# A change to a kernel

A Trainium2 kernel in Tile. Each change is traced through the code before it is run; then its result is given, and at the end why.

## The inputs

From the reference program:

~~~python
kernel_name = 'mk_gnn_resnorm_d4_gnn_r8_2e389d'
~~~

The reference program's inputs, by name, type and shape:

~~~text
x: float32 [12500, 32]
src: int32 [200000]
dst: int32 [200000]
edge_attr_10: float32 [200000, 10]
edge_attr_3: float32 [200000, 3]
edge_attr_5: float32 [200000, 5]
edge_weight: float32 [200000]
edge_weight1: float32 [200000, 1]
L0_gnn_W: float32 [6, 8, 8]
L1_gnn_lambda_max: float32 [1]
L1_gnn_cheb_W: float32 [96, 32]
L1_gnn_cheb_b: float32 [32]
L1_gnn_gat_W_src: float32 [32, 32]
L1_gnn_gat_b_src: float32 [32]
L1_gnn_gat_W_dst: float32 [32, 32]
L1_gnn_gat_b_dst: float32 [32]
L1_gnn_gat_attn: float32 [1, 32]
L2_gnn_W1: float32 [10, 16]
L2_gnn_W2: float32 [16, 896]
~~~

## The kernel

This version passes the check below. Parts that the changes do not touch are left out, as marked.

~~~python
import math
from contextlib import ExitStack, nullcontext
import concourse.bass as bass
import concourse.tile as tile
from concourse import mybir
from concourse.bass import ds
from concourse.masks import make_identity
from concourse._compat import with_exitstack
F32 = mybir.dt.float32
I32 = mybir.dt.int32
I16 = mybir.dt.int16
BF16 = mybir.dt.bfloat16
AF = mybir.ActivationFunctionType
ALU = mybir.AluOpType
AX = mybir.AxisListType
PSUM = bass.MemoryType.PSUM
DRAM = bass.MemoryType.DRAM
PE = mybir.EngineType.PE
DVE = mybir.EngineType.DVE
P = 128
N, E, D, M = 12500, 200000, 32, 8
NB = -(-N // P)
NP = NB * P
TAIL = N - (NB - 1) * P
U, GT = 4, 4
C = U * GT
NTICK = -(-E // (C * P))
NT = NTICK * C
NG = NTICK * GT
EP = NT * P
# ... lines 31 to 37 stand in the diff
F0 = 113
S3, S6, S10 = 1 / math.sqrt(3), 1 / math.sqrt(6), 1 / math.sqrt(10)
PW_S, PW_V = 0.17677669529663687, 0.25
INV_SQRT3, TANH_GAIN = 0.5773502691896258, 1.593
class Graph:
    def __init__(self, ctx, tc, a):
        nc = self.nc = tc.nc
        self.tc, self.a = tc, a
        const = ctx.enter_context(tc.tile_pool(name="const", bufs=1))
        self.ident = const.tile([P, P], F32, name="ident")
        make_identity(nc, self.ident)
        self.identb = const.tile([P, P], BF16, name="identb")
        nc.vector.tensor_copy(self.identb, self.ident)
        self.iota = const.tile([P, W * P], F32, name="iota")
        nc.gpsimd.iota(self.iota, pattern=[[1, W * P]], base=0, channel_multiplier=0,
                       allow_small_or_imprecise_dtypes=True)
        self.iotab = const.tile([P, W * P], BF16, name="iotab")
        nc.vector.tensor_copy(self.iotab, self.iota)
        self.pw = const.tile([P, W], F32, name="pw")
        nc.gpsimd.iota(self.pw, pattern=[[P, W]], base=0, channel_multiplier=1,
                       allow_small_or_imprecise_dtypes=True)
        self.dstf = const.tile([P, NG, U], F32, name="dstf")
        self.b0 = const.tile([P, NG], F32, name="b0")
        self.bcur = const.tile([P, NG], F32, name="bcur")
        self.bi = const.tile([1, NG], I32, name="bi")
        self.rel = const.tile([P, NG, U], F32, name="rel")
        self.relf = self.rel.rearrange("p g u -> p (g u)")
        rounds = const.tile([P, 1], I32, name="rounds")
        with tc.tile_pool(name="pre", bufs=1) as pre, \
                tc.tile_pool(name="preps", bufs=2, space=PSUM) as pps:
            dsti = pre.tile([P, NT], I32, name="dsti")
            nc.sync.dma_start(dsti, a["dst_col"])
            nc.vector.tensor_copy(self.dstf.rearrange("p g u -> p (g u)"), dsti)
            blk = pre.tile([P, NG, U], I32, name="blk")
            nc.vector.tensor_single_scalar(blk.rearrange("p g u -> p (g u)"), dsti, 7,
                                           op=ALU.arith_shift_right)
            mn = pre.tile([P, 2, NG], F32, name="mn")
            nc.vector.tensor_reduce(mn[:, 0, :], blk, AX.X, ALU.min)
            nc.vector.tensor_reduce(mn[:, 1, :], blk, AX.X, ALU.max)
            K = NG // 4
            mm = pre.tile([K, 8], F32, name="mm")
            for k in range(2):
                for c in range(4):
                    t = pps.tile([K, P], F32, name="t")
                    nc.tensor.transpose(t, mn[:, k, c * K:(c + 1) * K], self.ident)
                    nc.vector.tensor_reduce(mm[:, k * 4 + c:k * 4 + c + 1], t, AX.X,
                                            ALU.min if k == 0 else ALU.max)
            nc.vector.tensor_sub(mm[:, 4:8], mm[:, 4:8], mm[:, 0:4])
            span = pre.tile([P, NG], F32, name="span")
            for k, o in ((0, self.b0), (1, span)):
                bc = pps.tile([P, NG], F32, name="bc")
                for c in range(4):
                    nc.tensor.matmul(bc[:, c * K:(c + 1) * K],
                                     mm[:, k * 4 + c:k * 4 + c + 1].to_broadcast([K, P]),
                                     self.ident[:K, :K], start=True, stop=True)
                nc.vector.tensor_copy(o, bc)
            widest = pre.tile([P, 1], F32, name="widest")
            nc.vector.tensor_reduce(widest, span, AX.X, ALU.max)
            nc.vector.tensor_copy(rounds, widest)
            nc.vector.tensor_single_scalar(rounds, rounds, 1, op=ALU.arith_shift_right)
# ... lines 98 to 101 left out
    def over_edges(self, name, gathers, tiles, body, engines=(DVE,), before=None, dt=F32, unroll=2,
# ... lines 103 to 105 left out
        width, tdt = gathers[0].shape[1], gathers[0].dtype
        nc.vector.tensor_copy(self.bcur, self.b0)
        with tc.tile_pool(name=f"{name}_pipe", bufs=1) as pool, \
                tc.tile_pool(name=f"{name}_oh", bufs=ohbufs) as ohp, tc.For_i(0, self.rounds, 1):
            self.begin(self.bcur, before)
            nc.vector.tensor_scalar(self.bcur, self.bcur, float(W), float(NB), op0=ALU.add,
                                    op1=ALU.min)
            def load(pipe, s):
                idx = pipe.intermediate_tile([P, ng, C], I32, name="idx")
                nc.sync.dma_start(idx, a["ends"][ds(s, 1), :, 0:ng, :].rearrange("o p n c -> p (o n) c"))
                return idx
            def gather(pipe, s, idx):
                g = pipe.intermediate_tile([P, C, ng, width], tdt, name="g")
                for c in range(C):
                    for k, table in enumerate(gathers):
                        nc.gpsimd.indirect_dma_start(
                            out=g[:, c, k, :], out_offset=None, in_=table[:, :],
                            in_offset=bass.IndirectOffsetOnAxis(ap=idx[:, k, c:c + 1], axis=0))
                got = [g]
                for k, (shape, source) in enumerate(tiles):
                    t = pipe.intermediate_tile(shape, source(0).dtype, name=f"in{k}")
                    nc.sync.dma_start(t, source(s))
                    got.append(t)
# ... lines 129 to 137 left out
            tc.For_i_pipelined([load, gather, compute], 0, NTICK, 1, pool=pool, unroll=unroll,
                               staged_num_bufs=bufs)
    def begin(self, b, before=None):
        nc = self.nc
        nc.vector.tensor_copy(self.bi, b[0:1, :])
        nc.vector.scalar_tensor_tensor(
            self.rel, b[:, :, None].to_broadcast([P, NG, U]), -float(P), self.dstf,
# ... lines 145 to 147 left out
    def straight_on(self, name, table, tiles, steps, order, before=None, between=None, bufs=2):
        nc, tc, a = self.nc, self.tc, self.a
        with tc.tile_pool(name=f"{name}_ix", bufs=1) as one, \
                tc.tile_pool(name=f"{name}_rows", bufs=2) as rows:
            src = one.tile([P, NT], I32, name="src")
            nc.sync.dma_start(src, a["src_col"])
            self.begin(self.b0, before)
            state = {}
            for t in range(NTICK + len(steps)):
                if between is not None:
                    between.clear()
                for k in order:
                    if 0 <= t - 1 - k < NTICK:
                        state[t - 1 - k] = steps[k](t - 1 - k, *state[t - 1 - k])
                if t >= NTICK:
                    continue
                g = rows.tile([P, C, table.shape[1]], table.dtype, name="g", bufs=bufs)
                for c in range(C):
                    with tc.issue_after(between[c]) if between else nullcontext():
                        nc.gpsimd.indirect_dma_start(
                            out=g[:, c, :], out_offset=None, in_=table[:, :],
                            in_offset=bass.IndirectOffsetOnAxis(ap=src[:, t * C + c:t * C + c + 1],
                                                                axis=0))
                got = [g]
                for k, (shape, source, n) in enumerate(tiles):
                    i = rows.tile(shape, source(0).dtype, name=f"in{k}", bufs=n)
                    nc.sync.dma_start(i, source(t))
                    got.append(i)
                state[t] = got
    def block(self, k, after=(), engines=(DVE,)):
        with ExitStack() as stack:
            for i in after:
                stack.enter_context(self.tc.issue_after(i.ins))
            return self.nc.values_load(self.bi[0:1, ds(k, 1)], engines=engines, min_val=0, max_val=NB)
    def onehot(self, pool, k, dt):
        oh = pool.tile([P, U, W * P], dt, name="oh")
        for u in range(U):
            self.nc.vector.tensor_scalar(oh[:, u, :], self.iota if dt is F32 else self.iotab,
                                         self.relf[:, ds(k * U + u, 1)], None, op0=ALU.is_equal)
        return oh
    def add_to_nodes(self, psum, acc, b, oh, feat, width):
        nc = self.nc
        ps = psum.tile([P, W, width], F32, name="ps")
        for h in range(W):
            for u in range(U):
                nc.tensor.matmul(ps[:, h, :], oh[:, u, h * P:(h + 1) * P], feat(u),
                                 start=(u == 0), stop=(u == U - 1))
        to = acc[:, ds(b, W), 0:width]
        return nc.vector.tensor_tensor(to, to, ps, op=ALU.add)
class Counts:
    def __init__(self, ctx, tc, a, gr, dram):
        self.nc, self.tc, self.a, self.gr = tc.nc, tc, a, gr
        self.matrix = dram.tile([NP, 1 << PITCH], BF16, name="matrix")
        self.keyrow = dram.tile([NTICK, C * P], F32, name="keyrow")
        const = ctx.enter_context(tc.tile_pool(name="counts", bufs=1))
        self.flag = const.tile([1, 1], F32, name="flag")
        self.flagi = const.tile([1, 2], I32, name="flagi")
    def order(self, row16):
        nc, tc, a = self.nc, self.tc, self.a
        with tc.tile_pool(name="row", bufs=1) as rp, \
                tc.tile_pool(name="rowps", bufs=1, space=PSUM) as rps:
            dst = rp.tile([NTICK, C, P], I32, name="dst")
            nc.scalar.dma_start(dst.rearrange("s c e -> s (c e)"), a["dst_row"])
            src = rp.tile([NTICK, C, P], I32, name="src")
            nc.scalar.dma_start(src.rearrange("s c e -> s (c e)"), a["src_row"])
            r16 = rp.tile([NTICK, C * P], I16, name="r16")
            nc.vector.tensor_copy(r16, dst.rearrange("s c e -> s (c e)"))
            nc.scalar.dma_start(row16[:, :], r16)
            mn = rp.tile([NTICK, C], F32, name="mn")
# ... lines 217 to 250 stand in the diff
            one = rp.tile([NTICK, 1], F32, name="one")
            nc.vector.memset(one, 1.0)
            ps = rps.tile([1, 1], F32, name="ps")
            nc.tensor.matmul(ps, sums, one, start=True, stop=True)
            nc.vector.tensor_tensor(self.flag, self.gr.rounds_tile, ps, op=ALU.add)
            nc.vector.tensor_scalar(self.flag, self.flag, 1.0, None, op0=ALU.is_equal)
            nc.vector.tensor_copy(self.flagi[:, 0:1], self.flag)
    def simple(self):
        return self.nc.values_load(self.flagi[0:1, 0:1], min_val=0, max_val=1)
    def clear(self, s, zero):
# ... lines 261 to 346 stand in the diff
def split3(nc, pool, name, y, shape, y3=None):
    *outer, n = shape
    if y3 is None:
        y3 = pool.tile([P, *outer, 3, n], BF16, name=f"{name}3")
    r = pool.tile([P, *outer, n], F32, name=f"{name}r")
    nc.scalar.copy(y3[:, :, 0, :], y)
    nc.vector.tensor_tensor(r, y, y3[:, :, 0, :], op=ALU.subtract)
    nc.scalar.copy(y3[:, :, 1, :], r)
    nc.vector.tensor_tensor(y3[:, :, 2, :], r, y3[:, :, 1, :], op=ALU.subtract)
    return y3
def layernorm(tc, x, add):
    nc = tc.nc
    with tc.tile_pool(name="ln", bufs=1) as pool:
        y = pool.tile([P, NB, D], F32, name="y")
        sq = pool.tile([P, NB, D], F32, name="sq")
        m = pool.tile([P, NB], F32, name="m")
        v = pool.tile([P, NB], F32, name="v")
        nc.vector.tensor_add(y, x, add)
        nc.vector.tensor_reduce(m, y, AX.X, ALU.add)
        nc.vector.tensor_scalar(m, m, -1.0 / D, None, op0=ALU.mult)
        nc.vector.tensor_tensor(y, y, m[:, :, None].to_broadcast([P, NB, D]), op=ALU.add)
        nc.scalar.activation(sq, y, AF.Square)
        nc.vector.tensor_reduce(v, sq, AX.X, ALU.add)
        nc.vector.tensor_scalar(v, v, 1.0 / D, EPS, op0=ALU.mult, op1=ALU.add)
        nc.scalar.activation(v, v, AF.Sqrt)
        nc.vector.reciprocal(v, v)
        nc.vector.tensor_tensor(x, y, v[:, :, None].to_broadcast([P, NB, D]), op=ALU.mult)
def store_table(nc, table, x):
    if len(x.shape) == 4:
        x = x.rearrange("p b k d -> p b (k d)")
    to = table.rearrange("(b p) d -> p b d", p=P)
    h = NB // 2
    nc.sync.dma_start(to[:, :h, :], x[:, :h, :])
    nc.scalar.dma_start(to[:, h:, :], x[:, h:, :])
@with_exitstack
def kernel_body(ctx: ExitStack, tc: tile.TileContext, a: dict, out: bass.AP):
    nc = tc.nc
    gr = Graph(ctx, tc, a)
    ident = gr.ident
    node = ctx.enter_context(tc.tile_pool(name="node", bufs=1))
    dram = ctx.enter_context(tc.tile_pool(name="tables", bufs=1, space=DRAM))
    tables = [dram.tile([NP, D], F32, name=f"table{k}") for k in range(2)]
    tables3 = [dram.tile([NP, 3 * D], BF16, name=f"table3_{k}") for k in range(5)]
    row16 = dram.tile([NTICK, C * P], I16, name="row16")
    normal = dram.tile([P, NT * 4], F32, name="normal")
    counts = Counts(ctx, tc, a, gr, dram)
    counts.order(row16)
    x = node.tile([P, NB, D], F32, name="x")
    nc.vector.memset(x[:, NB - 1, :], 0.0)
    half = NB // 2
    for lo, hi in ((0, half), (half, NB - 1)):
        nc.scalar.dma_start(x[:, lo:hi, :],
                            a["x"][lo * P:hi * P, :].rearrange("(b p) d -> p b d", p=P))
    nc.scalar.dma_start(x[:TAIL, NB - 1, :], a["x"][(NB - 1) * P:N, :])
    deg = node.tile([P, NB], F32, name="deg")
    dinv = node.tile([P, NB], F32, name="dinv")
    with tc.tile_pool(name="l0a", bufs=1) as outer:
        acc = outer.tile([P, NB, D + 1], F32, name="acc")
        with tc.tile_pool(name="l0", bufs=1) as one, tc.tile_pool(name="l0w", bufs=2) as work:
# ... lines 406 to 412 left out
            with tc.tile_pool(name="l0ps", bufs=4, space=PSUM) as psum:
                done = []
                zero = one.tile([P, DC], BF16, name="zero")
                nc.vector.memset(zero, 0.0)
                def body(s, gx, sh, block, onehot):
                    counts.clear(s, zero)
# ... lines 419 to 430 left out
                    def cols(t, lo, n):
                        return t[:, :, lo:lo + n][:, :, :, None].to_broadcast([P, C, n, M])
                    def view(lo):
                        return ft[:, :, lo:lo + 3 * M].rearrange("p c (k m) -> p c k m", m=M)
                    prod(ft[:, :, 0:D], gx, sh[:, :, 0:1].to_broadcast([P, C, D]))
                    prod(view(32), f0[:, :, None, :].to_broadcast([P, C, 3, M]), cols(s1, 0, 3))
                    t3 = work.tile([P, C, M, 3], F32, name="t3")
                    prod(t3.rearrange("p c m j -> p c j m"), fx[:, :, 0:3, :], cols(s1, 0, 3))
                    nc.vector.tensor_reduce(ft[:, :, 56:64], t3, AX.X, ALU.add)
# ... lines 440 to 443 left out
                    nc.vector.tensor_tensor(view(64), ta, tb, op=ALU.subtract)
                    a9 = work.tile([P, C, 9], F32, name="a9")
                    for lo, step, k in ((1, 2, 1), (2, 4, 0), (5, 2, 3)):
                        nc.scalar.copy(a9[:, :, lo:lo + step + 1:step],
                                       sh[:, :, 4 + k:5 + k].to_broadcast([P, C, 2]))
                    nc.scalar.mul(a9[:, :, 4:5], sh[:, :, 6:7], 2 * S3)
                    for at, op in ((0, ALU.subtract), (8, ALU.add)):
                        nc.vector.scalar_tensor_tensor(a9[:, :, at:at + 1], sh[:, :, 6:7], -S3,
                                                       sh[:, :, 8:9], op0=ALU.mult, op1=op)
                    tc_ = work.tile([P, C, 3, M], F32, name="tc")
                    for j in range(3):
                        o = (ta, tb, tc_)[j]
                        prod(o, fx[:, :, j:j + 1, :].to_broadcast([P, C, 3, M]), cols(a9, 3 * j, 3))
                    nc.vector.tensor_tensor(ta, ta, tb, op=ALU.add)
                    nc.vector.tensor_tensor(view(88), ta, tc_, op=ALU.add)
                    for q in range(GT):
                        b, oh = block(q), onehot(q)
                        ps = psum.tile([F0, W * P], F32, name="psT")
                        for u in range(U):
                            nc.tensor.matmul(ps, ft[:, q * U + u, :], oh[:, u, :], start=(u == 0),
                                             stop=(u == U - 1))
                        to = accT[:, ds(b * P, W * P)]
                        done.append(nc.vector.tensor_tensor(to, to, ps, op=ALU.add))
                def sh(s):
                    return a["sh"][ds(s, 1)].rearrange("o p c k -> p (o c) k")
                with tc.If(counts.simple() > 0) as way:
                    done.clear()
                    with tc.tile_pool(name="l0oh", bufs=3) as ohp:
                        gr.straight_on("l0", a["x"], [([P, C, 9], sh, 4)], [lambda s, g, t: body(
                            s, g, t, lambda q: gr.block(s * GT + q, done[-LA:][:1]),
                            lambda q: gr.onehot(ohp, s * GT + q, F32))], (0,), bufs=4)
                with way.Else():
                    gr.over_edges("l0", [a["x"]], [([P, C, 9], sh)],
                                  lambda s, g, rest, block, onehot: body(s, g[:, :, 0, :], rest[0],
                                                                         block, onehot))
            with tc.tile_pool(name="l0ps2", bufs=2, space=PSUM) as psum:
                per = 14
                for b in range(0, NB, per):
                    ps = psum.tile([P, per, D + 1], F32, name="pn")
                    for k in range(per):
                        nc.tensor.matmul(ps[:, k, :], accT[:, (b + k) * P:(b + k + 1) * P], wbig,
                                         start=True, stop=True)
                    nc.scalar.copy(acc[:, b:b + per, :], ps)
# ... lines 487 to 490 left out
    counts.build()
    stack = node.tile([3 * D, D], F32, name="stack")
    nc.vector.tensor_tensor(stack, ident[:3 * D, 0:D], ident[:3 * D, D:2 * D], op=ALU.add)
    nc.vector.tensor_tensor(stack, stack, ident[:3 * D, 2 * D:3 * D], op=ALU.add)
    def sums(name, table, y3, t):
        with tc.If(counts.good > 0) as way:
            with tc.tile_pool(name=f"{name}f", bufs=1) as one, \
                    tc.tile_pool(name=f"{name}g", bufs=4) as rows, \
                    tc.tile_pool(name=f"{name}m", bufs=4) as mats, \
                    tc.tile_pool(name=f"{name}o", bufs=3) as ohp, \
                    tc.tile_pool(name=f"{name}d", bufs=1, space=PSUM) as psd, \
                    tc.tile_pool(name=f"{name}p", bufs=2, space=PSUM) as psum:
                src = one.tile([P, (NTICK - ST) * C], I32, name="src")
                nc.sync.dma_start(src, a["src_col"][:, ST * C:])
                nc.vector.tensor_copy(gr.bi, gr.b0[0:1, :])
                nc.vector.scalar_tensor_tensor(
                    gr.rel, gr.b0[:, :, None].to_broadcast([P, NG, U]), -float(P), gr.dstf,
                    op0=ALU.mult, op1=ALU.add)
                acc = one.tile([P, NBW - BF, 3 * D], F32, name="acc")
# ... lines 510 to 513 left out
                units = [(h, b) for h in range(DC // CH) for b in range(NB)]
                banks = []
                def dense(h, b):
# ... lines 517 to 519 left out
                    (nc.sync, nc.scalar)[b % 2].dma_start(
                        m, counts.matrix[b * P:(b + 1) * P, h * CH:(h + 1) * CH])
# ... lines 522 to 529 left out
                    for k in range(0, CH // P, per):
                        pt = psum.tile([P, per, D], F32, name="pt", tag="ps")
# ... lines 532 to 536 left out
                for s in range(ST, NTICK):
                    g = rows.tile([P, C, 3 * D], BF16, name="g")
                    for c in range(C):
                        at = (s - ST) * C + c
                        nc.gpsimd.indirect_dma_start(
                            out=g[:, c, :], out_offset=None, in_=table[:, :],
                            in_offset=bass.IndirectOffsetOnAxis(ap=src[:, at:at + 1], axis=0))
                    until = len(units) * (s - ST + 1) // (NTICK - ST)
# ... lines 545 to 547 left out
                    for q in range(GT):
                        k = s * GT + q
                        with tc.issue_after(ends[-LA].ins) if len(ends) >= LA else nullcontext():
                            b = nc.values_load(gr.bi[0:1, k:k + 1], engines=(DVE,), min_val=BF,
                                               max_val=NB)
                        oh = ohp.tile([P, U, W * P], BF16, name="oh")
                        for u in range(U):
                            nc.vector.tensor_scalar(oh[:, u, :], gr.iotab, gr.rel[:, k, u:u + 1], None,
                                                    op0=ALU.is_equal)
                        ends.append(gr.add_to_nodes(psum, acc, b - BF, oh,
# ... lines 558 to 561 left out
                e = DC // P
                nc.vector.tensor_copy(t[:, e:, :], acc[:, e - BF:NB - BF, 0:D])
                nc.vector.tensor_tensor(t[:, BF:e, :], t[:, BF:e, :], acc[:, 0:e - BF, 0:D], op=ALU.add)
        with way.Else():
            with tc.tile_pool(name=f"{name}s", bufs=1) as one, \
                    tc.tile_pool(name=f"{name}ps", bufs=4, space=PSUM) as psum:
                acc3 = one.tile([P, NBW, 3 * D], F32, name="acc3")
                def body(s, g, rest, block, onehot):
                    for q in range(GT):
                        gr.add_to_nodes(psum, acc3, block(q), onehot(q),
                                        lambda u: g[:, q * U + u, 0, :], 3 * D)
                nc.vector.memset(acc3, 0.0)
                gr.over_edges(name, [table], [], body, dt=BF16, unroll=4)
                nc.vector.tensor_tensor(t, acc3[:, 0:NB, 0:D], acc3[:, 0:NB, D:2 * D], op=ALU.add)
                nc.vector.tensor_tensor(t, t, acc3[:, 0:NB, 2 * D:], op=ALU.add)
    with tc.tile_pool(name="l1", bufs=1) as one, ExitStack() as after:
# ... lines 578 to 584 left out
        nc.sync.dma_start(bch, a["cheb_b"][None, :].to_broadcast([P, D]))
        bsd = one.tile([P, 2, D], F32, name="bsd")
        nc.sync.dma_start(bsd[:, 0, :], a["gat_b_src"][None, :].to_broadcast([P, D]))
        nc.sync.dma_start(bsd[:, 1, :], a["gat_b_dst"][None, :].to_broadcast([P, D]))
        attn = one.tile([P, D], F32, name="attn")
        nc.sync.dma_start(attn, a["gat_attn"].to_broadcast([P, D]))
        lam = one.tile([P, 1], F32, name="lam")
        nc.sync.dma_start(lam, a["lambda_max"][None, :].to_broadcast([P, 1]))
# ... lines 593 to 597 left out
        with tc.tile_pool(name="cheb", bufs=1) as cp:
            X = cp.tile([P, NB, 3 * D], F32, name="X")
            t = cp.tile([P, NB, D], F32, name="t")
            y3 = cp.tile([P, NB, 3, D], BF16, name="y3")
            dinv_b = dinv[:, :, None].to_broadcast([P, NB, D])
            for layer in range(2):
                nc.scalar.copy(X[:, :, 0:D], x if layer == 0 else h)
                for k in range(2):
                    xk = X[:, :, k * D:(k + 1) * D]
                    xn = X[:, :, (k + 1) * D:(k + 2) * D]
                    nc.vector.tensor_tensor(t, xk, dinv_b, op=ALU.mult)
                    table = tables3[2 * layer + k]
                    with tc.tile_pool(name=f"sp{layer}{k}", bufs=1) as sp:
                        store_table(nc, table, split3(nc, sp, "y", t, (NB, D), y3))
# ... lines 612 to 616 left out
                    if k == 1:
                        nc.vector.tensor_tensor(xn, xn, X[:, :, 0:D], op=ALU.subtract)
                with tc.tile_pool(name=f"mm{layer}", bufs=3) as work, \
                        tc.tile_pool(name=f"mmps{layer}", bufs=2, space=PSUM) as psum:
                    for b in range(0, NB, 4):
                        n = min(4, NB - b)
                        pt = psum.tile([3 * D, 4, P], F32, name="pt")
                        for k in range(n):
                            nc.tensor.transpose(pt[:, k, :], X[:, b + k, :], ident)
# ... lines 626 to 630 left out
                        nc.vector.tensor_tensor(h[:, b:b + n, :], po[:, :n, :],
                                                bch[:, None, :].to_broadcast([P, n, D]), op=ALU.add)
                    nc.vector.scalar_tensor_tensor(h, h, 0.01, h, op0=ALU.mult, op1=ALU.max)
        att = after.enter_context(tc.tile_pool(name="att", bufs=1))
        fd3 = att.tile([P, NBW, 3, D], BF16, name="fd3")
        nc.vector.memset(fd3[:, NB:, :, :], 0.0)
        with tc.tile_pool(name="gmm", bufs=3) as work, \
                tc.tile_pool(name="gmmps", bufs=2, space=PSUM) as psum:
            fs = work.tile([P, NB, D], F32, name="fs", bufs=1)
            fd = work.tile([P, NB, D], F32, name="fd", bufs=1)
            for b in range(0, NB, 4):
                n = min(4, NB - b)
                pt = psum.tile([D, 4, P], F32, name="pt")
                for k in range(n):
                    nc.tensor.transpose(pt[:, k, :], h[:, b + k, :], ident)
# ... lines 646 to 651 left out
                for k, o in ((0, fs), (1, fd)):
                    nc.vector.tensor_tensor(o[:, b:b + n, :], po[:, :n, k, :],
                                            bsd[:, k:k + 1, :].to_broadcast([P, n, D]), op=ALU.add)
            store_table(nc, tables[0], fs)
            split3(nc, work, "fd", fd, (NB, D), fd3[:, 0:NB])
        mx = att.tile([P, NBW], F32, name="mx")
        nc.vector.memset(mx, LOW)
        acc3 = att.tile([P, NBW, 3 * (D + 1)], F32, name="acc3")
        nc.vector.memset(acc3, 0.0)
        ncol = att.tile([P, NG, W], F32, name="ncol")
        ncolf = ncol.rearrange("p g w -> p (g w)")
        sel = att.tile([3 * C, C, P], BF16, name="sel")
        with tc.tile_pool(name="selp", bufs=1) as sp:
            m = sp.tile([3 * C, C], F32, name="m")
            nc.vector.tensor_tensor(m, ident[:3 * C, 0:C], ident[:3 * C, C:2 * C], op=ALU.add)
            nc.vector.tensor_tensor(m, m, ident[:3 * C, 2 * C:3 * C], op=ALU.add)
            nc.vector.tensor_copy(sel, m[:, :, None].to_broadcast([3 * C, C, P]))
        def before(bcur):
            for w in range(W):
                nc.vector.tensor_scalar(ncol[:, :, w], bcur, float(P), gr.pw[:, w:w + 1],
                                        op0=ALU.mult, op1=ALU.add)
        def attend(name, over, deep):
            with tc.tile_pool(name=f"{name}w", bufs=2) as work, \
                    tc.tile_pool(name=f"{name}o", bufs=deep) as keep, \
                    tc.tile_pool(name=f"{name}pr", bufs=2, space=PSUM) as psr, \
                    tc.tile_pool(name=f"{name}pp", bufs=1, space=PSUM) as psp:
                last = []
                def prep(s, gx, row):
                    oht = keep.tile([P, GT, W, U * P], BF16, name="oht")
                    pf = work.tile([P, C, 3, D], F32, name="pf", bufs=1)
                    for q in range(GT):
                        for w in range(W):
                            i = nc.vector.tensor_scalar(
                                oht[:, q, w, :], row[:, q * U * P:(q + 1) * U * P],
                                ncolf[:, ds((s * GT + q) * W + w, 1)], None, op0=ALU.is_equal)
                        b = gr.block(s * GT + q, [i, *last], (PE,))
                        ps = psp.tile([P, U, 3 * D], F32, name="pf")
                        for u in range(U):
                            for w in range(W):
                                i = nc.tensor.matmul(
                                    ps[:, u, :], oht[:, q, w, u * P:(u + 1) * P],
                                    fd3[:, ds(b + w, 1)].rearrange("p o k d -> p (o k d)"),
                                    start=(w == 0), stop=(w == W - 1))
                        last[:] = [i] if isinstance(s, int) or q < GT - 1 else []
                        nc.scalar.copy(pf[:, q * U:(q + 1) * U],
                                       ps.rearrange("p u (k d) -> p u k d", k=3))
# ... lines 698 to 702 left out
                    nc.vector.tensor_tensor(z, z, attn[:, None, :].to_broadcast([P, C, D]), op=ALU.mult)
                    lg = keep.tile([P, 1, C], F32, name="lg")
                    nc.vector.tensor_reduce(lg[:, 0, :], z, AX.X, ALU.add)
                    l3 = split3(nc, work, "l", lg, (1, C))
                    pt = psp.tile([3 * C, P], BF16, name="pt")
                    nc.tensor.transpose(pt, l3.rearrange("p o k c -> p (o k c)"), gr.identb)
# ... lines 709 to 711 left out
                def main(s, gx, oht, lg, lt):
                    mo = work.tile([P, GT * W, 1], F32, name="mo")
                    mw = work.tile([P, GT * W, 1], F32, name="mw")
                    for q in range(GT):
# ... lines 716 to 721 left out
                        b = gr.block(s * GT + q, [i])
                        here = mx[:, ds(b, W)]
# ... lines 724 to 732 left out
                def post(s, gx, oht, lg, mo, mw):
                    nc.vector.tensor_tensor(mo, mo, mw, op=ALU.subtract)
# ... lines 735 to 743 left out
                    nc.vector.tensor_reduce(lm, pm, AX.X, ALU.add)
                    nc.vector.tensor_tensor(lm, lg[:, 0, :], lm, op=ALU.subtract)
# ... lines 746 to 748 left out
                    i = nc.vector.tensor_tensor(ft[:, :, 0:D], gx,
                                                ft[:, :, D:D + 1].to_broadcast([P, C, D]), op=ALU.mult)
                    f3 = split3(nc, work, "ft", ft, (C, D + 1))
                    for q in range(GT):
                        po = psp.tile([P, U, W * P], BF16, name="po")
                        for u in range(U):
                            for w in range(W):
                                nc.tensor.transpose(po[:, u, w * P:(w + 1) * P],
                                                    oht[:, q, w, u * P:(u + 1) * P], gr.identb)
                        oh = work.tile([P, U, W * P], BF16, name="oh")
                        nc.scalar.copy(oh, po)
                        b = gr.block(s * GT + q, [i])
                        ps = psp.tile([P, W, 3 * (D + 1)], F32, name="ps", bufs=2)
# ... lines 762 to 766 left out
                        for w in range(W):
                            to = acc3[:, ds(b + w, 1), :].rearrange("p o f -> p (o f)")
# ... lines 769 to 792 left out
    with tc.tile_pool(name="l2a", bufs=1) as outer:
        acc3 = outer.tile([P, NBW, 3 * D], F32, name="acc3")
        nc.vector.memset(acc3, 0.0)
        with tc.tile_pool(name="l2", bufs=1) as one:
# ... lines 797 to 804 left out
            with tc.tile_pool(name="w2p", bufs=1) as wp:
# ... lines 806 to 826 left out
            with tc.tile_pool(name="nv", bufs=1) as np_:
# ... lines 828 to 848 left out
            def gated(name, over):
                with tc.tile_pool(name=f"{name}w", bufs=2) as work, \
                        tc.tile_pool(name=f"{name}v", bufs=1) as work1, \
                        tc.tile_pool(name=f"{name}oh", bufs=2 * GT) as ohp, \
                        tc.tile_pool(name=f"{name}pw", bufs=2, space=PSUM) as psw, \
                        tc.tile_pool(name=f"{name}pp", bufs=1, space=PSUM) as psp:
                    products, last = [], []
                    def prep(s, g, row, emb, n):
# ... lines 857 to 859 left out
                        for q in range(GT):
# ... lines 861 to 867 left out
                            ps = psp.tile([P, U, 3 * D], F32, name="pd")
# ... lines 869 to 874 left out
                            at = (q % 2) * U
# ... lines 876 to 997 left out
    with tc.tile_pool(name="l3s", bufs=1) as one:
        t = one.tile([P, NB, D], F32, name="t")
        y3 = one.tile([P, NB, 3, D], BF16, name="y3")
        with tc.tile_pool(name="sp3", bufs=1) as sp:
# ... lines 1002 to 1006 left out
def _layout(i):
    import numpy as np
    def edges(v, pad):
# ... lines 1010 to 1015 left out
    src, dst = edges(i["src"], 0), edges(i["dst"], NP - 1)
# ... lines 1017 to 1024 left out
        for lo, c in ((32, 2), (64, 4), (88, 5)):
# ... lines 1026 to 1078 left out
~~~

## The check

Each version is built for the chip and then run in the instruction-level simulator with its race detector on. The run must end, and the outputs must be finite and agree with the reference within bounds. A version can fail by a data race, a semaphore race, a deadlock, NaN or inf, wrong values, a read of memory that it has not written, or a refusal by the build. The simulator fills memory that was never written with NaN and refuses most reads of bytes that still belong to an earlier tile. Tile gives a tile its slot at its first write; tiles of one tag take their slots in the order in which the code first writes them, while other ready work may be reordered; a deadlock over slots is found when the kernel is built.

## Change 1, to the kernel above

~~~diff
--- before.py
+++ after.py
@@ -31,7 +31,8 @@
 W = 2
 NBW = NB + W
 ST, DC, CH, PITCH, BF = 68, 6144, 3072, 13, 46
-KT = 17
+SA, KT = 10, 16
+KEY = 512
 LA = 8
 LOW = -1.0e30
 EPS = 1e-5
@@ -217,34 +218,46 @@
             mx = rp.tile([NTICK, C], F32, name="mx")
             nc.vector.tensor_reduce(mn, dst, AX.X, ALU.min)
             nc.vector.tensor_reduce(mx, dst, AX.X, ALU.max)
-            gm = rp.tile([NTICK, GT], F32, name="gm")
-            nc.vector.tensor_reduce(gm, mn.rearrange("s (q u) -> s q u", u=U), AX.X, ALU.min)
-            gi = rp.tile([NTICK, GT], I32, name="gi")
-            nc.vector.tensor_copy(gi, gm)
-            nc.vector.tensor_single_scalar(gi, gi, 7, op=ALU.arith_shift_right)
-            nc.vector.tensor_scalar(gm, gi, float(P), None, op0=ALU.mult)
-            key = rp.tile([NTICK, GT, U * P], F32, name="key")
-            nc.vector.tensor_tensor(key, dst.rearrange("s (q u) e -> s q (u e)", u=U),
-                                    gm[:, :, None].to_broadcast([NTICK, GT, U * P]), op=ALU.subtract)
-            nc.vector.scalar_tensor_tensor(key, src.rearrange("s (q u) e -> s q (u e)", u=U),
-                                           float(W * P), key, op0=ALU.mult, op1=ALU.add)
-            nc.scalar.dma_start(self.keyrow[:, :], key.rearrange("s q e -> s (q e)"))
-            nx = rp.tile([NTICK, C], F32, name="nx")
+            key = rp.tile([NTICK, C * P], I32, name="key")
+            nc.vector.tensor_single_scalar(key, dst.rearrange("s c e -> s (c e)"), KEY - 1,
+                                           op=ALU.bitwise_and)
+            keyf = rp.tile([NTICK, C * P], F32, name="keyf")
+            nc.vector.scalar_tensor_tensor(keyf, src.rearrange("s c e -> s (c e)"), float(KEY), key,
+                                           op0=ALU.mult, op1=ALU.add)
+            nc.scalar.dma_start(self.keyrow[:, :], keyf)
+            nx = rp.tile([NTICK, 2 * C], F32, name="nx")
             nc.vector.memset(nx, 1.0e9)
-            nc.sync.dma_start(nx[0:NTICK - 1, :], mn[1:NTICK, :])
-            early = rp.tile([NTICK, 2], F32, name="early")
-            nc.gpsimd.iota(early[:, 0:1], pattern=[[0, 1]], base=0, channel_multiplier=1,
+            nc.vector.tensor_copy(nx[:, 0:C], mn)
+            nc.sync.dma_start(nx[0:NTICK - 1, C:], mn[1:NTICK, :])
+            mxn = rp.tile([NTICK, C], F32, name="mxn")
+            nc.vector.memset(mxn, 0.0)
+            nc.vector.tensor_copy(mxn[:, 0:C - 1], mx[:, 1:C])
+            nc.scalar.dma_start(mxn[0:NTICK - 1, C - 1:C], mx[1:NTICK, 0:1])
+            tick = rp.tile([NTICK, 1], F32, name="tick")
+            nc.gpsimd.iota(tick, pattern=[[0, 1]], base=0, channel_multiplier=1,
                            allow_small_or_imprecise_dtypes=True)
-            nc.vector.tensor_scalar(early[:, 1:2], early[:, 0:1], float(ST), None, op0=ALU.is_ge)
-            nc.vector.tensor_scalar(early[:, 0:1], early[:, 0:1], float(ST), None, op0=ALU.is_lt)
-            bad = rp.tile([NTICK, 4, C], F32, name="bad")
-            nc.vector.tensor_tensor(bad[:, 0, 0:C - 1], mx[:, 0:C - 1], mn[:, 1:C], op=ALU.is_gt)
-            nc.vector.tensor_tensor(bad[:, 0, C - 1:C], mx[:, C - 1:C], nx[:, 0:1], op=ALU.is_gt)
-            nc.vector.tensor_tensor(bad[:, 1, :], mx, nx, op=ALU.is_ge)
-            nc.vector.tensor_scalar(bad[:, 1, :], bad[:, 1, :], early[:, 0:1], None, op0=ALU.mult)
-            nc.vector.tensor_scalar(bad[:, 2, :], mx, float(DC), early[:, 0:1], op0=ALU.is_ge,
+            of = rp.tile([NTICK, 5], F32, name="of")
+            nc.vector.tensor_scalar(of[:, 0:1], tick, float(SA), None, op0=ALU.is_lt)
+            nc.vector.tensor_scalar(of[:, 1:2], tick, float(ST), None, op0=ALU.is_lt)
+            nc.vector.tensor_tensor(of[:, 2:3], of[:, 1:2], of[:, 0:1], op=ALU.subtract)
+            nc.vector.tensor_scalar(of[:, 3:4], tick, float(ST), None, op0=ALU.is_ge)
+            nc.vector.tensor_scalar(of[:, 4:5], tick, float(SA - 1), of[:, 2:3], op0=ALU.is_equal,
+                                    op1=ALU.add)
+            bad = rp.tile([NTICK, 6, C], F32, name="bad")
+            nc.vector.tensor_tensor(bad[:, 0, :], mx, nx[:, 1:C + 1], op=ALU.is_gt)
+            nc.vector.tensor_tensor(bad[:, 1, :], mx, nx[:, C:], op=ALU.is_ge)
+            nc.vector.tensor_scalar(bad[:, 1, :], bad[:, 1, :], of[:, 0:1], None, op0=ALU.mult)
+            nc.vector.tensor_tensor(bad[:, 2, :], mx, nx[:, 2:C + 2], op=ALU.is_ge)
+            nc.vector.tensor_scalar(bad[:, 2, 0:C - 1], bad[:, 2, 0:C - 1], of[:, 2:3], None,
+                                    op0=ALU.mult)
+            nc.vector.tensor_scalar(bad[:, 2, C - 1:C], bad[:, 2, C - 1:C], of[:, 4:5], None,
+                                    op0=ALU.mult)
+            nc.vector.tensor_scalar(bad[:, 3, :], mx, float(DC), of[:, 1:2], op0=ALU.is_ge,
                                     op1=ALU.mult)
-            nc.vector.tensor_scalar(bad[:, 3, :], mn, float(BF * P), early[:, 1:2], op0=ALU.is_lt,
+            nc.vector.tensor_scalar(bad[:, 4, :], mn, float(BF * P), of[:, 3:4], op0=ALU.is_lt,
+                                    op1=ALU.mult)
+            nc.vector.tensor_tensor(mxn, mxn, mn, op=ALU.subtract)
+            nc.vector.tensor_scalar(bad[:, 5, :], mxn, float(KEY), of[:, 1:2], op0=ALU.is_ge,
                                     op1=ALU.mult)
             sums = rp.tile([NTICK, 1], F32, name="sums")
             nc.vector.tensor_reduce(sums, bad.rearrange("s k c -> s (k c)"), AX.X, ALU.add)
@@ -261,86 +274,123 @@
         self.nc.scalar.dma_start(self.matrix[ds(s * P, P), 0:DC], zero)
     def build(self):
         nc, tc, a, gr = self.nc, self.tc, self.a, self.gr
+        T0, T1 = SA * C, ST * C
         with tc.tile_pool(name="cnt", bufs=1) as one, tc.tile_pool(name="cntw", bufs=2) as work, \
                 tc.tile_pool(name="cntps", bufs=1, space=PSUM) as psum:
-            val = one.tile([P, C, ST], BF16, name="val")
+            val = one.tile([P, T1], BF16, name="val")
             nc.vector.memset(val, 0.0)
             with tc.If(self.simple() > 0):
-                src = one.tile([P, NT], I32, name="src")
-                nc.sync.dma_start(src, a["src_col"])
-                dst = one.tile([P, NT], I32, name="dst")
-                nc.scalar.dma_start(dst, a["dst_col"])
-                key = one.tile([P, NT], F32, name="key")
-                nc.vector.scalar_tensor_tensor(
-                    key.rearrange("p (g u) -> p g u", u=U), gr.b0[:, :, None].to_broadcast([P, NG, U]),
-                    -float(P), gr.dstf, op0=ALU.mult, op1=ALU.add)
-                nc.vector.scalar_tensor_tensor(key, src, float(W * P), key, op0=ALU.mult, op1=ALU.add)
-                nc.vector.tensor_single_scalar(src, src, PITCH, op=ALU.logical_shift_left)
-                nc.vector.tensor_tensor(src, src, dst, op=ALU.bitwise_or)
-                spare = one.tile([P, -(-ST // 32), 32], I32, name="spare")
-                nc.gpsimd.iota(spare, pattern=[[-(1 << PITCH) // P, -(-ST // 32)], [1, 32]],
+                src = one.tile([P, T1], I32, name="src")
+                nc.sync.dma_start(src, a["src_col"][:, 0:T1])
+                dst = one.tile([P, T1], I32, name="dst")
+                nc.scalar.dma_start(dst, a["dst_col"][:, 0:T1])
+                key = one.tile([P, T1], F32, name="key")
+                low = one.tile([P, T1], I32, name="low")
+                nc.vector.tensor_single_scalar(low, dst, KEY - 1, op=ALU.bitwise_and)
+                nc.vector.scalar_tensor_tensor(key, src, float(KEY), low, op0=ALU.mult, op1=ALU.add)
+                at = one.tile([P, T1], I32, name="at")
+                nc.vector.tensor_single_scalar(at, src, PITCH, op=ALU.logical_shift_left)
+                nc.vector.tensor_tensor(at, at, dst, op=ALU.bitwise_or)
+                spare = one.tile([P, 16, KT], I32, name="spare")
+                nc.gpsimd.iota(spare, pattern=[[-(1 << PITCH) // P, 16], [1, KT]],
                                base=((NP - 1) << PITCH) // P, channel_multiplier=0)
                 lane = one.tile([P, 1], I32, name="lane")
                 nc.gpsimd.iota(lane, pattern=[[0, 1]], base=0, channel_multiplier=1)
-                spare = spare.rearrange("p r j -> p (r j)")
                 nc.vector.tensor_single_scalar(spare, spare, 7, op=ALU.logical_shift_left)
-                nc.vector.tensor_tensor(spare, spare, lane.to_broadcast(spare.shape), op=ALU.bitwise_or)
-                for c in range(C):
-                    to = src.rearrange("p (s c) -> p c s", c=C)[:, c, 0:ST]
-                    nc.vector.tensor_tensor(to, to, spare[:, 0:ST], op=ALU.bitwise_xor)
+                nc.vector.tensor_tensor(spare, spare, lane[:, :, None].to_broadcast([P, 16, KT]),
+                                        op=ALU.bitwise_or)
+                MANY = 512
                 wgt = one.tile([P, P], F32, name="wgt")
                 nc.gpsimd.iota(wgt, pattern=[[1, P]], base=0, channel_multiplier=-1,
                                allow_small_or_imprecise_dtypes=True)
-                nc.vector.tensor_scalar(wgt, wgt, 0.0, 255.0, op0=ALU.is_lt, op1=ALU.mult)
+                nc.vector.tensor_scalar(wgt, wgt, 0.0, float(MANY - 1), op0=ALU.is_lt, op1=ALU.mult)
                 wgtb = one.tile([P, P], BF16, name="wgtb")
-                nc.vector.tensor_scalar(wgtb, wgt, 1.0, None, op0=ALU.add)
-                idx = one.tile([P, C, ST], I32, name="idx")
+                nc.vector.tensor_scalar(wgtb, wgt, 1.0, float(MANY), op0=ALU.add, op1=ALU.min)
+                idx = one.tile([P, T1], I32, name="idx")
                 flat = self.matrix.rearrange("n (d o) -> (n d) o", o=1)
+                keys = self.keyrow.rearrange("s e -> (s e)")[None]
+                def place(eq, others, tiles, sp):
+                    k = eq.shape[1]
+                    nc.vector.tensor_tensor(eq[:, :, 0], eq[:, :, 0],
+                                            wgtb[:, None, :].to_broadcast([P, k, P]), op=ALU.mult)
+                    n = work.tile([P, k], F32, name=f"n{others}")
+                    nc.vector.tensor_reduce(n, eq[:, :, 0:1 + others].rearrange("p k o e -> p k (o e)"),
+                                            AX.X, ALU.add)
+                    if others:
+                        seen = work.tile([P, k], F32, name="seen")
+                        nc.vector.tensor_reduce(seen, eq[:, :, 2], AX.X, ALU.add)
+                        nc.vector.scalar_tensor_tensor(n, seen, float(MANY), n, op0=ALU.mult, op1=ALU.add)
+                    nc.vector.scalar_tensor_tensor(tiles(val), n, float(MANY), n, op0=ALU.is_lt,
+                                                   op1=ALU.mult)
+                    first = work.tile([P, k], I32, name=f"first{others}")
+                    nc.vector.tensor_scalar(first, n, float(MANY), -1.0, op0=ALU.is_lt, op1=ALU.mult)
+                    to = work.tile([P, k], I32, name=f"to{others}")
+                    nc.vector.tensor_tensor(to, tiles(at), sp, op=ALU.bitwise_xor)
+                    nc.vector.tensor_tensor(to, to, first, op=ALU.bitwise_and)
+                    nc.vector.tensor_tensor(tiles(idx), to, sp, op=ALU.bitwise_xor)
+                def scatter(t, **kw):
+                    i = nc.gpsimd.indirect_dma_start(
+                        out=flat, out_offset=bass.IndirectOffsetOnAxis(ap=idx[:, t:t + 1], axis=0),
+                        in_=val[:, t:t + 1], in_offset=None, **kw).ins
+                    tc.stamp_issue_order_token(i, "counts")
+                    tc.declare_no_dep(i, group="written", reason="other places")
+                    return i
                 last = []
-                for c in range(C):
-                    now = []
-                    for s in range(0, ST, KT):
-                        row = work.tile([P, KT, P], F32, name="row")
-                        nc.sync.dma_start(row, self.keyrow.rearrange("s (c e) -> s c e", e=P)
-                                          [s:s + KT, c, :][None].to_broadcast([P, KT, P]))
-                        own = key.rearrange("p (s c) -> p s c", c=C)[:, s:s + KT, c:c + 1]
-                        eq = work.tile([P, KT, P], BF16, name="eq")
-                        nc.vector.tensor_tensor(eq, row, own.to_broadcast([P, KT, P]), op=ALU.is_equal)
-                        nc.vector.tensor_tensor(eq, eq, wgtb[:, None, :].to_broadcast([P, KT, P]),
-                                                op=ALU.mult)
-                        n = work.tile([P, KT], F32, name="n")
-                        nc.vector.tensor_reduce(n, eq, AX.X, ALU.add)
-                        nc.vector.scalar_tensor_tensor(val[:, c, s:s + KT], n, 256.0, n, op0=ALU.is_lt,
-                                                       op1=ALU.mult)
-                        first = work.tile([P, KT], I32, name="first")
-                        nc.vector.tensor_scalar(first, n, 256.0, -1.0, op0=ALU.is_lt, op1=ALU.mult)
-                        nc.vector.tensor_tensor(
-                            first, first, src.rearrange("p (s c) -> p c s", c=C)[:, c, s:s + KT],
-                            op=ALU.bitwise_and)
-                        nc.vector.tensor_tensor(idx[:, c, s:s + KT], first, spare[:, s:s + KT],
-                                                op=ALU.bitwise_xor)
-                        for j in range(s, s + KT):
-                            i = nc.gpsimd.indirect_dma_start(
-                                out=flat, out_offset=bass.IndirectOffsetOnAxis(
-                                    ap=idx[:, c, j:j + 1], axis=0),
-                                in_=val[:, c, j:j + 1], in_offset=None, compute_op=ALU.add).ins
-                            tc.stamp_issue_order_token(i, "counts")
-                            tc.declare_no_dep(i, group=f"counts{c}", reason="other places")
-                            tc.add_to_no_dep_group(f"counts{c}", i)
-                            if not now:
-                                for e in last:
-                                    tc.add_manual_dep(i, e.name, mybir.DependencyInfo(
-                                        mybir.DependencyClass.Sync, mybir.DependencyReason.DATA),
-                                        reason="a node's edges may be in the next tile")
-                            now.append(i)
+                for b in range((T1 - T0) // KT):
+                    t = T0 + b * KT
+                    row = work.tile([P, KT + 2, P], F32, name="row")
+                    lo, hi = int(t == T0), KT + 2 - (t + KT == T1)
+                    nc.sync.dma_start(row[:, lo:hi].rearrange("p k e -> p (k e)"),
+                                      keys[:, (t - 1 + lo) * P:(t - 1 + hi) * P]
+                                      .to_broadcast([P, (hi - lo) * P]))
+                    for o in range(0, lo):
+                        nc.vector.memset(row[:, o, :], -1.0)
+                    for o in range(hi, KT + 2):
+                        nc.vector.memset(row[:, o, :], -1.0)
+                    eq = work.tile([P, KT, 3, P], BF16, name="eq")
+                    for o, k in ((1, 0), (2, 1), (0, 2)):
+                        nc.vector.tensor_tensor(eq[:, :, k], row[:, o:o + KT], key[:, t:t + KT, None]
+                                                .to_broadcast([P, KT, P]), op=ALU.is_equal)
+                    place(eq, 1, lambda v: v[:, t:t + KT], spare[:, b % 8])
+                    for k in range(KT):
+                        i = scatter(t + k)
+                        tc.declare_no_dep(i, group="added", reason="other places")
+                        if t + k > T0:
+                            tc.add_to_no_dep_group("written", i)
+                        else:
+                            last = [i]
+                    if b % 3 or b // 3 >= C:
+                        continue
+                    c, now = b // 3, []
+                    row = work.tile([P, SA, P], F32, name="early")
+                    nc.scalar.dma_start(row, self.keyrow.rearrange("s (c e) -> s c e", e=P)
+                                        [0:SA, c, :][None].to_broadcast([P, SA, P]))
+                    eq = work.tile([P, SA, 1, P], BF16, name="eqe")
+                    nc.vector.tensor_tensor(eq[:, :, 0], row, key[:, c:T0:C, None]
+                                            .to_broadcast([P, SA, P]), op=ALU.is_equal)
+                    place(eq, 0, lambda v: v[:, c:T0:C], spare[:, 8 + c % 8, 0:SA])
+                    for t in range(c, T0, C):
+                        i = scatter(t, compute_op=ALU.add)
+                        tc.declare_no_dep(i, group=f"added{c}", reason="other places")
+                        tc.add_to_no_dep_group(f"added{c}", i)
+                        tc.add_to_no_dep_group("added", i)
+                        if not now:
+                            for e in last:
+                                tc.add_manual_dep(i, e.name, mybir.DependencyInfo(
+                                    mybir.DependencyClass.Sync, mybir.DependencyReason.DATA),
+                                    reason="a node's edges may be in the next tile")
+                        now.append(i)
                     last = now
-            most = one.tile([P, 1], F32, name="most")
-            nc.vector.tensor_reduce(most, val.rearrange("p c s -> p (c s)"), AX.X, ALU.max)
+            most = one.tile([P, 2], F32, name="most")
+            nc.vector.tensor_reduce(most[:, 0:1], val[:, 0:T0], AX.X, ALU.max)
+            nc.vector.tensor_reduce(most[:, 1:2], val[:, T0:T1], AX.X, ALU.max)
+            nc.vector.scalar_tensor_tensor(most[:, 0:1], most[:, 0:1], float(C), most[:, 1:2],
+                                           op0=ALU.mult, op1=ALU.max)
             ps = psum.tile([1, P], F32, name="ps")
-            nc.tensor.transpose(ps, most, gr.ident)
+            nc.tensor.transpose(ps, most[:, 0:1], gr.ident)
             m = one.tile([1, 1], F32, name="m")
             nc.vector.tensor_reduce(m, ps, AX.X, ALU.max)
-            nc.vector.tensor_scalar(m, m, 16.0, None, op0=ALU.is_le)
+            nc.vector.tensor_scalar(m, m, 256.0, None, op0=ALU.is_le)
             nc.vector.tensor_tensor(self.flag, self.flag, m, op=ALU.mult)
             nc.vector.tensor_copy(self.flagi[:, 1:2], self.flag)
             self.good = nc.values_load(self.flagi[0:1, 1:2], min_val=0, max_val=1)
~~~

### Trace

1. The diff in order.
- Constants: `SA, KT = 10, 16` and `KEY = 512` replace `KT = 17`.
- `order`: `key` becomes I32, a new `keyf` goes to `keyrow`, `nx` grows to 2*C columns, `mxn`, `tick` and `of` are new, and `bad` has six rows.
- `build` set-up: `val` and `idx` become [P, T1], `src`/`dst`/`key` shrink to T1 columns, `low` and `at` are new, `spare` becomes [P, 16, KT], and the weight becomes 512.
- `build` loop: `place`, `scatter`, 58 batches of plain scatters, and 16 interleaved groups of accumulating scatters.
- Tail: `most` has two columns, with limit 256.

2. Counts. NTICK = 98, C = 16, T0 = 160, T1 = 1088. The difference 928 divided by 16 is exactly 58 batches. The early groups run at b = 0, 3, ..., 45, which gives c = 0..15, so all 160 early tiles are scattered (10 per group).

3. Are all bytes in `order` written before they are read? `nx` is memset, columns 0..15 are copied from `mn`, and rows 0..96 of columns 16..31 come from `mn[1:NTICK, :]`; row 97 keeps 1e9. The slices `nx[:, 1:C + 1]` and `nx[:, 2:C + 2]` end at columns 17 and 18 of 32. `mxn` is memset, then copied, then its last column is loaded. In `bad`, row 2 is written in full before its two partial scalings, and the other five rows are written whole. `of` gets columns 0, 1, 2, 3, 4 in dependency order. Nothing is left unwritten.

4. Is the key exact and unambiguous? The largest key is at most 12499*512 + 511 = 6,399,999, below 2^24, so fp32 holds it. Only the low nine bits of dst survive, so neighbouring tiles must span fewer than 512 nodes. `bad[:, 5, :]` tests the next tile's max minus this tile's min against KEY for ticks below ST. Since `bad[:, 0, :]` forces tile order, the previous-tile comparison is covered as well.

5. Weights. `wgt` holds e - p; where that is negative, `wgtb` is 511 + 1 = 512, elsewhere 1. Both are exact in bf16. A lane with an earlier equal key in its own tile gets n >= 512, hence val 0 and first 0. A first lane gets first = -1, and `((at ^ sp) & first) ^ sp` yields `at`; otherwise it yields `sp`. The Trainium skill states that bit-vector ops are exact on the 32-bit lane.

6. Middle batch, b = 20: t = 480, row holds tiles 479..496. Slot k=0 uses row offset 1 (own), k=1 offset 2 (next), k=2 offset 0 (previous). The sum over `0:1 + others` covers own and next; `seen` covers previous and multiplies by 512. A pair in tiles t and t+1 is therefore written once from t and diverted at t+1. Can it also lie in t+2? `bad[:, 2, :]` forbids mx >= the min two tiles on, for ticks 10..67. Plain overwriting is thus right.

7. Ends. For b = 0, lo = 1: slot 0 gets -1.0 and the DMA starts at tile 160. For b = 57, t = 1072, hi = 17: slot 17 gets -1.0. Tile 1088 belongs to the sparse path from ST on, so its counts must not be folded in. Keys are nonnegative, so -1.0 never matches. All 18 slots are written in each case.

8. The seam: tile 159 is added, tile 160 is written. Could an add land before the write? Tile 160 stays out of group "written", so an add keeps its ordinary dependency; in addition `last = [i]` gives the first add of group 0 a Sync edge on it. Later groups chain through `last`. Could an early tile share a node with 161? `of[:, 4:5]` is 1 at tick 9, so for tile 159 mx < mn of tile 161; order across tiles extends that to every earlier tile. The no-dependency declaration against tiles 161 onward is therefore true for real places.

9. Within one add group the tiles are 16 apart, and `bad[:, 1, :]` compares mx with the next tick's same column for ticks 0..9. Their places are disjoint. Only the first of a group carries the edges; later ones follow on the same queue under the issue token, after that wait has been met.

10. Spare cells. Row is 12543 - r with r = 0..15, hence 12528..12543, above every real node (12500); column is j*128 + lane, at most 15*128 + 127 = 2047. Within one DMA the lanes differ, so no index repeats. Plain batches use r = b % 8, early ones r = 8 + c % 8; the latter are chained.

11. Can batch b and b + 8 write the same spare cell unordered? Both are in "written", so no data edge joins them. For b up to 42, two add groups lie between, and the later waits on the earlier one's DMAs, ten of them over the eight software DMA processors. That reaches earlier scatters only if a processor's count covers its predecessors. For b = 43..49 against 51..57 no such pair lies between. The distance is at least 128 DMAs on one queue, and the Trainium skill warns that queue order is not completion order. Both writers store 0, so the value cannot differ. Whether the ticks on the shared processors order them is not settled by printed lines; this is a residual risk.

12. Operands. `tensor_scalar` with an immediate and a [P,1] pointer appeared before in this function. Views such as `eq[:, :, 0:2]` merge (strides 128 and 1). The scatter keeps the [P,1] offset form, and accumulation remains on gpsimd as the Trainium skill requires. The lambdas over t and c are called at once, before t is rebound.

13. Space. The work pool holds per slot 9216 + 12288 + 5120 + 2560 bytes, about 29 KiB, doubled 58 KiB. The `cnt` pool is about 32 KiB. The graph constants and node tiles add a few tens of KiB, far below 208 KiB.

14. Tail. Early counts times 16, or late counts, must be at most 256, where bf16 is exact; a failure sets the flag to 0 and takes the Else path. `val` is memset outside the If, so the reduction is defined in both cases.

15. Weighing. The seam, the pair counting and the coverage all close. The riskiest access is the reuse of spare cells by plain scatters; its value is harmless, and `spare[:, b % 8]` keeps reuse 128 DMAs apart. The forecast is a pass, with a data race as the main alternative.

Verdict before the run: it passes the check (chance of passing: 69 in 100).

### Result

The version passed the check. It also gave the right result on a Trainium2 chip.

## Why change 1 passed

A near version failed with a data race:

~~~text
RaceCondition: Single-core race (core 0)
WRITE(matrix_167) without proper synchronization with prior op WRITE(matrix_167) that updates DMASW2_49 to 3152, but this WRITE only waited on DMASW2_49 >= 3136. Both are SDMA packets (numbered per (queue, engine) ring, over the whole run, in the order their producers registered them): prior is packet #1570 on SWDGE queue 0 (qPoolDynamic) engine 15; current is packet #1571 on SWDGE queue 0 (qPoolDynamic) engine 3: different SDMA engines of one queue, and nothing but a waited semaphore orders packets across engines. Remedy: wait the earlier DMA's semaphore before issuing the later one, or keep  [cut]
[cut]
~~~

From that version to this one:

~~~diff
--- before.py
+++ after.py
@@ -315,5 +315,10 @@
                                             wgtb[:, None, :].to_broadcast([P, k, P]), op=ALU.mult)
                     n = work.tile([P, k], F32, name=f"n{others}")
-                    nc.vector.tensor_reduce(n, eq.rearrange("p k o e -> p k (o e)"), AX.X, ALU.add)
+                    nc.vector.tensor_reduce(n, eq[:, :, 0:1 + others].rearrange("p k o e -> p k (o e)"),
+                                            AX.X, ALU.add)
+                    if others:
+                        seen = work.tile([P, k], F32, name="seen")
+                        nc.vector.tensor_reduce(seen, eq[:, :, 2], AX.X, ALU.add)
+                        nc.vector.scalar_tensor_tensor(n, seen, float(MANY), n, op0=ALU.mult, op1=ALU.add)
                     nc.vector.scalar_tensor_tensor(tiles(val), n, float(MANY), n, op0=ALU.is_lt,
                                                    op1=ALU.mult)
@@ -329,5 +334,5 @@
                         in_=val[:, t:t + 1], in_offset=None, **kw).ins
                     tc.stamp_issue_order_token(i, "counts")
-                    tc.declare_no_dep(i, group="written", reason="other places, or the same value")
+                    tc.declare_no_dep(i, group="written", reason="other places")
                     return i
                 last = []
@@ -344,8 +349,8 @@
                         nc.vector.memset(row[:, o, :], -1.0)
                     eq = work.tile([P, KT, 3, P], BF16, name="eq")
-                    for o, k in ((1, 0), (0, 1), (2, 2)):
+                    for o, k in ((1, 0), (2, 1), (0, 2)):
                         nc.vector.tensor_tensor(eq[:, :, k], row[:, o:o + KT], key[:, t:t + KT, None]
                                                 .to_broadcast([P, KT, P]), op=ALU.is_equal)
-                    place(eq, 2, lambda v: v[:, t:t + KT], spare[:, b % 8])
+                    place(eq, 1, lambda v: v[:, t:t + KT], spare[:, b % 8])
                     for k in range(KT):
                         i = scatter(t + k)
~~~

The place most easily broken is a (src, dst) pair whose edges lie in two adjacent tiles. All plain scatters after tile `T0` declare no dependency on one another through `group="written"`, so no data edge orders two of them that hit one matrix cell. In this version only the earlier tile writes the cell: `seen` counts matches in the previous tile and `n` gains `seen * float(MANY)`, so the later tile has n >= 512, `first` 0, `val` 0 and a spare place. The earlier tile adds the matches in the next tile to its own, at most 128 + 128 = 256 < 512. `bad[:, 2, :]` excludes pairs two tiles apart.

The near version summed own, previous and next with weight 1 for both neighbours, so both tiles wrote the same total to the same cell; its reason said "or the same value". The detector rejected two unordered WRITEs of `matrix_167`. The message gives no addresses; the pair is likely two neighbouring tiles, given packets #1570 and #1571. The later WRITE waited for 3136, one DMA increment of 16 short of the 3152 to which the earlier one brings the semaphore. The deciding rule, in the message and the Trainium skill: only a waited semaphore orders packets across DMA engines. Equal values do not excuse it.

The trace in hindsight. Step 6 decided it: "written once from t and diverted at t+1" is exactly what separates this version from the near one. Step 8 closes the seam and step 10 the spare addresses.

Step 13 is false in one figure: "about 32 KiB" for the `cnt` pool; its large tiles add up to 30,080 bytes, about 29.4 KiB. The conclusion stands.

Step 11's "the value cannot differ" is true but is no defence: the near version's two writers also agreed. Its ordering of spare-cell reuse rests on an unseen builder rule. The pass shows no reported race there in that run; whether a reused spare cell was hit is not shown. The chip result shows the right values once, not an ordering.

To carry over. When scatters are declared free of dependencies on one another, check that each destination cell has a single writer among them or that a waited semaphore orders its writers; two unordered writers of the same value still race under this check.
